# A change to a kernel

A Trainium2 kernel in raw Bass. Each change is traced through the code before it is run; then its result is given, and at the end why.

## The inputs

From the reference program:

~~~python
kernel_name = 'mk_hybrid_d1_jaxref_r8_8c02e3'
~~~

The reference program's inputs, by name, type and shape:

~~~text
L0_attn_a_x: float32 [8, 512, 128]
L0_attn_a_W_qkv: float32 [128, 384]
L0_attn_a_W_out: float32 [128, 128]
L0_attn_b_w_qkv: float32 [384, 128]
L0_attn_b_w_ky: float32 [128, 128]
L0_attn_b_w_proj: float32 [128, 128]
L0_ffn_sg_w: float32 [256, 128]
L0_ffn_su_w: float32 [256, 128]
L0_ffn_sd_w: float32 [128, 256]
L0_ffn_router_w: float32 [8, 128]
L0_ffn_routing_bias: float32 [8]
L0_ffn_wg: float32 [8, 256, 128]
L0_ffn_wu: float32 [8, 256, 128]
L0_ffn_wd: float32 [8, 128, 256]
~~~

## The kernel

This version passes the check below. Parts that the changes do not touch are left out, as marked.

~~~python
from contextlib import ExitStack
import numpy as np
import concourse.bass as bass
from concourse import mybir
F32 = mybir.dt.float32
F32R = mybir.dt.float32r
ALU = mybir.AluOpType
ACT = mybir.ActivationFunctionType
AX = mybir.AxisListType
B, T, D = 8, 512, 128
H, HD = 16, 8
TT = T // 128
E, INNER = 9, 256
IC = INNER // 128
ROUTED = E - 1
SCALE = HD ** -0.5
LN_EPS = 1e-5
EPS = 1e-6
CLIP_LO, CLIP_HI = float(np.exp(np.float32(-15.0))), float(np.exp(np.float32(15.0)))
ROPE_BASE = 500000.0
GROUPS = H // 4
PARTS = 4
HALF = H // 2
OW = HALF * HD + HALF
OT = 2 * OW
def shape_constants():
# ... lines 27 to 41 left out
    rows = np.array([[0, 0], [1, 0], [0, 1], [1, 1]], dtype=np.float32)
# ... lines 43 to 48 left out
WEIGHTS = {"w_qk_rot": 2 * D, "w_qkv": 3 * D, "w_out": D, "b_q": GROUPS * 128, "b_ky": GROUPS * 128,
           "b_k": GROUPS * 128, "b_v": D, "b_proj": D,
           "w_gate": E * INNER, "w_up": E * INNER, "w_down": E * IC * D, "w_router": ROUTED,
           "router_bias": TT * ROUTED}
def build(nc, x_in, ins, out):
    ctx = ExitStack()
    with ctx:
        def sb(name, shape, dtype=F32):
            return ctx.enter_context(nc.sbuf_tensor(name, shape, dtype))
        def sem(name):
            return ctx.enter_context(nc.semaphore(name))
        psum = ctx.enter_context(nc.psum_tensor("psum", [128, 8, 512], F32))
        def bank(n, width=512):
            return psum[:, n, 0:width]
        x_res = sb("x_res", [128, (B + 1) * TT * D])
        const = {k: sb(k, [128, w]) for k, w in CONSTANTS.items() if not k.startswith("rope")}
        w = {k: sb(k, [128, n]) for k, n in WEIGHTS.items()}
        ident = const["identity"]
        stats = sb("stats", [128, TT, 6])
        mean_var = sb("mean_var", [128, TT, 2])
        var_eps = sb("var_eps", [128, TT])
        neg_half = sb("neg_half", [128, TT])
        rstd = sb("rstd", [128, TT])
        x_hat = sb("x_hat", [128, TT, D])
        xT = sb("xT", [128, T])
        def xs(n, t=0, tiles=1):
            return x_res[:, bass.ds((n - 1) * (TT * D) + t * D, tiles * D)]
# ... lines 76 to 82 stand in the diff
                eng.sem_inc(s, k)
        stacks = sb("stacks", [128, (H + 2 + GROUPS) * T], F32R)
        x_high, x_low = (sb(k, [128, T], F32R)[:] for k in ("x_high", "x_low"))
        ring_a = sb("ring_a", [128, 8 * T])
        ring_b = sb("ring_b", [128, 8 * T])
        r_rows = sb("r_rows", [128, 2, GROUPS * T])
        values = sb("values", [128, TT, H, OW])
        kv_bd = sb("kv_bd", [128, D + H])
        oT = sb("oT", [128, T])
        o_tok = sb("o_tok", [128, TT, D])
        den = sb("den", [128, TT, H])
        rec = sb("rec", [128, TT, H])
# ... lines 95 to 98 left out
        dram_r = nc.dram_tensor("r_scratch", (H, 128), F32, kind="Internal").ap()
# ... lines 100 to 104 left out
        class Norm:
            def __init__(self, name, used, used_count, used_before=0):
                self.used, self.used_count, self.used_before = used, used_count, used_before
                self.stats_done, self.mean_done, self.var_ready, self.hat_ready = signals(
                    "vector", name, stats_done=TT, mean_done=TT, var_ready=1, hat_ready=TT)
                self.rstd_ready, = signals("pool", name, rstd_ready=1)
                self.turned, = signals("tensor", name, turned=1)
                self.xT_ready, = signals("scalar", name, xT_ready=1)
                self.go = sem(f"{name}_go")
            def vector_stats(self, v, n):
                for t in range(TT):
                    nc.vector.bn_stats(stats[:, t, :], xs(n, t)).then_inc(self.stats_done, 1)
                v.wait_ge(self.stats_done, n * TT + TT)
                v.wait_ge(self.hat_ready, n * TT)
                v.sem_inc(self.go, 1)
# ... lines 120 to 122 left out
                nc.vector.tensor_scalar(var_eps[:], mean_var[:, :, 1], LN_EPS, None, ALU.add).then_inc(self.var_ready, 1)
# ... lines 124 to 126 left out
            def vector_hat(self, v, n):
                v.wait_ge(self.rstd_ready, n + 1)
                v.wait_ge(self.turned, n)
                for t in range(TT):
                    nc.vector.tensor_scalar(x_hat[:, t, :], xs(n, t), mean_var[:, t, 0:1], rstd[:, t:t + 1],
                                            ALU.subtract, ALU.mult).then_inc(self.hat_ready, 1)
            def tensor_turn(self, pe, n, to):
                pe.wait_ge(self.hat_ready, n * TT + TT)
                pe.wait_ge(self.xT_ready, n)
                for t in range(TT):
                    mm = nc.tensor.transpose(bank(to)[:, t * 128:(t + 1) * 128], x_hat[:, t, :], ident[:])
                mm.then_inc(self.turned, 1)
            def scalar_copy(self, a, n, frm):
                a.wait_ge(self.turned, n + 1)
                a.wait_ge(self.used, n * self.used_count - self.used_before)
                nc.scalar.copy(xT[:], bank(frm)).then_inc(self.xT_ready, 1)
        def num_den(first_bank):
            return psum[:, first_bank:first_bank + 2, :].rearrange("p b (t n) -> p (b t) n", t=2)
# ... lines 145 to 161 left out
        tiles = lambda ap: ap.rearrange("p (t n) -> p t n", t=TT)
        def attn_a_tensor(pe):
            na.tensor_turn(pe, 1, 6)
            with pe.Fori(1, B + 1) as b:
# ... lines 166 to 172 left out
                for t in range(TT):
                    lhsT = xT[:, t * 128:(t + 1) * 128]
                    nc.tensor.matmul(bank(2 + t, 2 * D), lhsT, w["w_qkv"][:, D:3 * D], start=True, stop=True)
                    mm = nc.tensor.matmul(psum[:, 2 + t, 2 * D:3 * D], lhsT, w["w_qk_rot"][:, D:2 * D],
# ... lines 177 to 182 left out
                for t in range(TT):
                    mm = nc.tensor.matmul(bank(7, D + 1), tiles(k_feat)[:, t, :], v_ones[:, t, :],
# ... lines 185 to 187 left out
                for t in range(TT):
                    mm = nc.tensor.matmul(num_den(0)[:, t, 0:D + H], tiles(q_feat)[:, t, :], kv_bd[:],
# ... lines 190 to 192 left out
                for t in range(TT):
                    mm = nc.tensor.transpose(tiles(bank(7))[:, t, :], o_tok[:, t, :], ident[:])
                mm.then_inc(a_oT, 1)
                pe.wait_ge(a_oTc, b + 1)
                for t in range(TT):
                    mm = nc.tensor.matmul(tiles(bank(2))[:, t, :], oT[:, t * 128:(t + 1) * 128], w["w_out"][:],
# ... lines 199 to 268 left out
        class Experts:
# ... lines 270 to 283 left out
            def tensor(self, pe):
# ... lines 285 to 287 left out
                with pe.Fori(1, B + 1) as b:
                    pe.wait_ge(self.norm.xT_ready, b + 1)
                    pe.wait_ge(self.logit_ready, b)
                    for t in range(TT):
                        mm = nc.tensor.matmul(psum[:, 7, t * ROUTED:(t + 1) * ROUTED], xT[:, t * 128:(t + 1) * 128],
# ... lines 293 to 296 left out
                    for e in range(E + 1):
                        if e < E:
                            for c in range(IC):
                                pe.wait_ge(self.hidden, b * EC + max(e * IC + c - 1, 0))
                                for g in range(2):
                                    for n, (wp, xp) in enumerate(PRODUCTS):
                                        mm = nc.tensor.matmul(bank(2 * g + c), w_parts[:, g, wp, e, c, :],
# ... lines 304 to 307 left out
                        if e > 0:
# ... lines 309 to 311 left out
                            for t in range(TT):
                                for c in range(IC):
                                    mm = nc.tensor.matmul(tiles(bank(4 + (e - 1) % 2))[:, t, :],
# ... lines 315 to 341 left out
            def routing(self, v, b, links):
                for n in links:
# ... lines 344 to 352 left out
                    if n == 0:
                        ins = nc.vector.tensor_scalar(score, route[:, 0], 1.0, None, ALU.add)
                    elif n == 1:
                        ins = nc.vector.reciprocal(prob, score)
                    elif n in (2, 8):
                        if n == 8:
                            k, source = 3, left
                        ins = nc.vector.tensor_reduce(best[:, k], source, AX.X, ALU.max)
                    elif n in (3, 9):
                        ins = tt(score, source, spread(best[:, k]), ALU.is_equal)
                    elif n in (4, 10):
                        ins = tt(score, score, rank, ALU.mult)
                    elif n in (5, 11):
                        ins = nc.vector.tensor_reduce(best[:, k + 1], score, AX.X, ALU.max)
                    elif n in (6, 12):
                        ins = tt(chosen, score, spread(best[:, k + 1]), ALU.is_equal)
                    elif n == 7:
                        ins = nc.vector.scalar_tensor_tensor(left, first, -2.0, prob, ALU.mult, ALU.add)
                    elif n == 13:
                        ins = tt(best[:, 2], best[:, 0], best[:, 3], ALU.add)
                    elif n == 14:
                        ins = nc.vector.reciprocal(best[:, 5], best[:, 2])
                    elif n == 15:
                        ins = tt(score, first, second, ALU.add)
                    elif n == 16:
                        ins = tt(score, score, prob, ALU.mult)
                    else:
                        tt(gate_weight[:], score, spread(best[:, 5]), ALU.mult).then_inc(self.weight_ready, 1)
                        continue
                    ins.then_inc(self.chain, 1)
            def vector_parts(self, v, n):
                v.wait_ge(self.x_high, n + 1)
                nc.vector.tensor_tensor(x_low, bank(6), x_high.bitcast(F32), ALU.subtract).then_inc(self.x_low, 1)
            def vector(self, v):
# ... lines 387 to 395 left out
                with v.Fori(1, B + 1) as b:
                    v.wait_ge(self.logits, b + 1)
                    v.wait_ge(self.exp_ready, b)
                    nc.vector.tensor_tensor(logit[:], by_expert(bank(7, TT * ROUTED)), by_expert(w["router_bias"][:]),
                                            ALU.add).then_inc(self.logit_ready, 1)
                    for e in range(E + 1):
                        if e < E:
                            for c in range(IC):
# ... lines 404 to 406 left out
                                nc.vector.tensor_tensor(hidden[:, e % 2, c, :], bank(2 + c), silu_out[:, c, :],
                                                        ALU.mult).then_inc(self.hidden, 1)
# ... lines 409 to 415 left out
                        if e > 0:
                            v.wait_ge(self.y, b * E + e)
                            y = tiles(bank(4 + (e - 1) % 2))
                            if e == 1:
                                nc.vector.tensor_tensor(xs(b, 0, TT), bank(4), xs(b, 0, TT), ALU.add).then_inc(self.x, 1)
# ... lines 421 to 423 left out
                            for t in range(TT):
                                nc.vector.scalar_tensor_tensor(xs(b, t), y[:, t, :], gate_weight[:, t, e - 2:e - 1],
                                                               xs(b, t), ALU.mult, ALU.add).then_inc(self.x, 1)
                        if e == E - 1:
                            self.vector_parts(v, b + 1)
        UNITS = [(k, k) for k in range(TT)] + [(k, q) for k in range(TT) for q in range(k + 1, TT)]
        NA, NB = 2 * TT, len(UNITS) // 2
        KA, KB = NA * GROUPS, NB * GROUPS
        TICKS = "B0 A0 A1 B1 A2 A3 B2 A4 A5 B3 A6 B4 A7".split()
        NT = len(TICKS)
        assert [t for t in TICKS if t[0] == "A"] == [f"A{i}" for i in range(NA)]
        A_STEPS = [(3, 0), (0, 0), (3, 1), (0, 1), (2, 0), (1, 0), (2, 1), (1, 1)]
# ... lines 436 to 441 stand in the diff
        stack_k = stacks[:, (H + 2) * T:].rearrange("p (g n) -> p g n", g=GROUPS)
        high, stack_q = x_high, x_low
        exps = ring_a[:].rearrange("p (r a n) -> p r a n", r=RING, a=2)
        ring = ring_b[:].rearrange("p (r n) -> p r n", r=RING)
        half_sums = sb("half_sums", [OW, 2, T])
        exp_sums, exp_sums_eps, r_tok = (sb(k, [128, TT, 4]) for k in ("exp_sums", "exp_sums_eps", "r_tok"))
        r_rowsT = sb("r_rowsT", [TT * 4, 128])
        def zero_stacks(eng, engine, heads, zeroed):
            engine.memset(head_q[:, heads[0]:heads[1], :].bitcast(F32), 0.0).then_inc(zeroed, 1)
        class LogAttention:
# ... lines 452 to 466 stand in the diff
                self.r_copied, = signals("scalar", "b", passed=3 / 4, r_copied=4)
                self.high, = signals("scalar", "b", passed=1 / 4, high=3 * GROUPS)
                self.mask_a, = signals("pool", "b", passed=1 / 2, mask_a=KA)
                self.mask_b, = signals("pool", "b", mask_b=2 * GROUPS)
                self.stored, self.spread = sem("b_stored"), sem("b_spread")
                self.zeroed_pool, self.zeroed_vector = sem("b_zeroed_pool"), sem("b_zeroed_vector")
                self.norm = Norm("b", self.stack_product, 3 * GROUPS, 3 * (GROUPS - 1))
                self.go, self.sync_go = sem("b_mask_go"), sem("b_sync_go")
                self.done = (self.x, B + 1, self.norm)
# ... lines 476 to 482 stand in the diff
                pe.wait_ge(self.stack, b * 3 * GROUPS + 3 * s + piece)
                g = (s + 3) % GROUPS
                weight = w[("b_q", "b_ky", "b_k")[piece]]
                nc.tensor.matmul(bank(4), weight[:, g * 128:(g + 1) * 128], xT[:], start=True,
                                 stop=True).then_inc(self.stack_product, 1)
            def score(self, pe, b, s, t, alone=False):
                n = s * NT + t
                kind, i = TICKS[t][0], int(TICKS[t][1])
                before = n - 2
                bs, bt = divmod(before % (GROUPS * NT), NT)
                wrapped = before < 0
                bk, bi = TICKS[bt][0], int(TICKS[bt][1])
                if bk == "A":
                    pe.wait_ge(self.exp, b * KA + bs * NA + bi + 1 - (KA if wrapped else 0))
                else:
                    pe.wait_ge(self.abs, b * KB + bs * NB + bi + 1 - (KB if wrapped else 0))
                if s == 0 and t < 2:
                    pe.wait_ge(self.exp, b * KA)
                if alone:
                    pe.wait_ge(self.exp, b * KA + s * NA + i)
                first = 2 * (n % 2)
                if kind == "A":
# ... lines 505 to 511 stand in the diff
                                              stack_ky[:, (s + 1) % 2, 0:(qb + 1) * 128], start=True, stop=True)
                    mm.then_inc(self.a_score, 1)
                else:
                    for m, (kb, qb) in enumerate(UNITS[2 * i:2 * i + 2]):
                        mm = nc.tensor.matmul(bank(first + m), stack_k[:, s, kb * 128:(kb + 1) * 128],
                                              head_q[:, 4 * s:4 * s + 4, qb * 128:(qb + 1) * 128],
# ... lines 518 to 526 stand in the diff
                    pe.wait_ge(self.ln, b * KB + s * NB + i + 1)
# ... lines 528 to 535 stand in the diff
                if m == 1:
                    mm.then_inc(self.sum_b, 1)
            def turn_r(self, pe, b, s):
# ... lines 539 to 605 stand in the diff
                    if kind == "A" and stage_a:
                        a.wait_ge(self.a_score, b * KA + s * NA + i + 1)
                        a.wait_ge(self.exp_sum, b * KA + s * NA + i + 1 - RING)
                        width = (A_STEPS[i][0] + 1) * 128
                        nc.scalar.activation(exps[:, i % RING, :, 0:width], psum[:, first:first + 2, 0:width],
                                             ACT.Exp, scale=SCALE).then_inc(self.exp, 1)
                    if kind == "B" and stage_b:
                        step = s * NB + i
                        a.wait_ge(self.b_score, b * KB + step + 1)
                        a.wait_ge(self.sum_b, b * KB + step + 1 - RING)
                        nc.scalar.activation(ring[:, step % RING, :].rearrange("p (a n) -> p a n", a=2),
                                             psum[:, first:first + 2, :], ACT.Abs, scale=SCALE).then_inc(self.abs, 1)
# ... lines 618 to 631 stand in the diff
                    if t == 12 and s == 0:
# ... lines 633 to 642 stand in the diff
                self.norm.scalar_copy(a, 1, 7)
# ... lines 644 to 660 stand in the diff
                    v.wait_ge(self.b_score, b * KB + s * NB)
                out = (stack_q, stack_ky[:, s % 2, :], stack_k[:, g, :])[piece]
                nc.vector.scalar_tensor_tensor(out, high.bitcast(F32), const["minus_low"][:, min(piece, 1):min(piece, 1) + 1],
                                               bank(4), ALU.mult, ALU.add).then_inc(self.stack, 1)
# ... lines 665 to 671 stand in the diff
            def sum_exps(self, v, b, s, i):
                qb, pair = A_STEPS[i]
# ... lines 674 to 682 stand in the diff
                    v.wait_ge(self.r_turned, b * 4 + s)
                    nc.vector.reciprocal(r_tok[:], exp_sums_eps[:]).then_inc(self.r_ready, 1)
                for t, tick in enumerate(TICKS):
                    kind, i = tick[0], int(tick[1])
                    if kind == "A" and stage_a:
# ... lines 688 to 695 stand in the diff
                        if i == 0:
                            v.wait_ge(self.spread, self.spreads(b, s) - 16)
                        for m, (kb, qb) in enumerate(UNITS[2 * i:2 * i + 2]):
                            part = ring[:, step % RING, m * T:(m + 1) * T]
                            ins = nc.vector.scalar_tensor_tensor(part, part, EPS, r_rows[:, s % 2, qb * T:(qb + 1) * T],
                                                                 ALU.add, ALU.mult)
                        ins.then_inc(self.ratio, 1)
                    if t - 1 in BUILD:
                        self.build_stack(v, b, s, BUILD[t - 1])
                    if not stage_b:
                        continue
                    if t == 2 and s == 0:
# ... lines 708 to 713 stand in the diff
                self.norm.vector_hat(v, 1)
                zero_stacks(v, nc.vector, (H // 2, H), self.zeroed_vector)
                v.wait_ge(self.zeroed_vector, 1)
                v.wait_ge(self.zeroed_pool, 1)
# ... lines 718 to 765 stand in the diff
                        nc.gpsimd.affine_select(out=r, in_=r, pattern=[[0, 8], [1, 128]], compare_op=ALU.is_ge,
                                                fill=0.0, base=0, channel_multiplier=-1).then_inc(self.mask_b, 1)
                    if tick == "A3" and stage_b and s == 0:
                        self.norm.pool_rstd(p, b + 1)
            def pool(self, p):
# ... lines 771 to 776 stand in the diff
                    for s in range(GROUPS):
                        self.pool_slot(p, b, s)
            def spread_r(self, sp, b, s, first=False):
                if not first:
                    sp.wait_ge(self.spread, self.spreads(b, s) - 16)
                    sp.sem_inc(self.sync_go, 1)
                sp.wait_ge(self.r_copied, b * 4 + s + 1)
                sp.sem_inc(self.sync_go, 1)
                sp.dma_start(dram_r, r_rowsT[:]).then_inc(self.stored, 16)
                sp.wait_ge(self.stored, self.spreads(b, s))
                sp.sem_inc(self.sync_go, 1)
                sp.wait_ge(self.ratio, b * KB + s * NB)
                sp.sem_inc(self.sync_go, 1)
                sp.dma_start(r_rows[:, (s + 1) % 2, :],
                             dram_r.rearrange("h n -> (h n)").unsqueeze(0).broadcast_to([128, GROUPS * T])
                             ).then_inc(self.spread, 16)
            def sync(self, sp):
                after(sp, self.previous)
                self.spread_r(sp, 0, 3, first=True)
                with sp.Fori(1, B + 1) as b:
                    for s in range(GROUPS):
                        self.spread_r(sp, b, s)
                sp.wait_ge(self.spread, 16 * (4 * B + 1))
        def diagonal(ap):
            return bass.AP(ap.tensor, ap.offset, [ap.ap[0], [OW + HD, HALF], [1, HD]])
        ffn_1 = Experts("f1", (a_x, B + 1, na))
# ... lines 803 to 807 left out
        def _(s):
            def load(name, signal):
                dst = {"rope_q": ring_b[:, 0:2 * T], "rope_k": ring_b[:, 2 * T:2 * T + 2 * TT * D]}.get(name)
                if dst is None:
                    dst = (const[name] if name in const else w[name])[:]
                s.dma_start(dst, ins[name]).then_inc(signal, 16)
# ... lines 814 to 824 left out
            with s.Fori(1, B + 1) as b:
# ... lines 826 to 828 left out
                s.sem_inc(store_go, 1)
                s.dma_start(target, source).then_inc(stored, 16)
            s.wait_ge(stored, 16 * B)
        @block.gpsimd
        def _(p):
            start(p, "pool")
            nc.gpsimd.memset(neg_half[:], -0.5).then_inc(setup, 1)
            nc.gpsimd.memset(x_res[:, B * TT * D:], 0.0).then_inc(setup, 1)
# ... lines 837 to 879 left out
def lay_out(inputs):
    w_qkv = inputs["L0_attn_a_W_qkv"]
    turned = np.arange(D).reshape(H, 2, HD // 2)[:, ::-1].reshape(-1)
# ... lines 883 to 916 left out
~~~

## The check

Each version is built for the chip and then run in the instruction-level simulator with its race detector on. The run must end, and the outputs must be finite and agree with the reference within bounds. A version can fail by a data race, a semaphore race, a deadlock, NaN or inf, wrong values, a read of memory that it has not written, or a refusal by the build. The simulator fills memory that was never written with NaN and refuses most reads of bytes that still belong to an earlier tile.

## Change 1, to the kernel above

~~~diff
--- before.py
+++ after.py
@@ -76,7 +76,7 @@
         starts = {engine: [] for engine in ("tensor", "vector", "scalar", "pool")}
         def signals(engine, prefix, passed=1.0, **steps):
             made = [(sem(f"{prefix}_{name}"), k) for name, k in steps.items()]
-            starts[engine] += [(s, int(k * passed)) for s, k in made if passed]
+            starts[engine] += [(s, int(k * passed)) for s, k in made if int(k * passed)]
             return [s for s, _ in made]
         def start(eng, engine):
             for s, k in starts[engine]:
@@ -436,6 +436,10 @@
         BUILD = {0: 0, 7: 1, 10: 2}
         HALVES = {1: (3, 0), 2: (3, 1), 3: (4, 0), 4: (4, 1), 5: (0, 0), 6: (0, 1), 8: (1, 0), 9: (1, 1), 11: (2, 0), 12: (2, 1)}
         LOGS = {2: 0, 5: 1, 8: 2, 11: 3}
+        POOL_STEPS = "A0 A1 B0 A2 A3 B1 Q0 A4 Q1 A5 Q2 A6 Q3 A7".split()
+        TURN_R = (7, 3, 3, 3)
+        LAG = 2
+        POOL_FROM = 0
         RING = 4
         head_q = stacks[:, 0:H * T].rearrange("p (h n) -> p h n", h=H)
         stack_ky = stacks[:, H * T:(H + 2) * T].rearrange("p (g n) -> p g n", g=2)
@@ -452,15 +456,16 @@
             def __init__(self, previous):
                 self.previous = previous
                 (self.v_product, self.b_score, self.sum_b, self.num, self.oT, self.y) = signals(
-                    "tensor", "b", v_product=1, b_score=KB, sum_b=KB, num=1, oT=1, y=1)
+                    "tensor", "b", v_product=1, b_score=KB, sum_b=KB, num=2, oT=1, y=1)
                 self.a_score, = signals("tensor", "b", passed=1 / 2, a_score=KA)
                 self.r_turned, = signals("tensor", "b", passed=3 / 4, r_turned=4)
                 self.stack_product, = signals("tensor", "b", passed=1 / 4, stack_product=3 * GROUPS)
                 (self.v_ready, self.ratio, self.den, self.rec, self.o, self.x) = signals(
-                    "vector", "b", v_ready=TT, ratio=KB, den=1, rec=1, o=2, x=1)
+                    "vector", "b", v_ready=2, ratio=KB, den=2, rec=2, o=2, x=1)
                 self.clip, self.exp_sum = signals("vector", "b", passed=1 / 2, clip=KA, exp_sum=KA)
                 self.sum_eps, self.r_ready = signals("vector", "b", passed=3 / 4, sum_eps=4, r_ready=4)
-                self.stack, self.head_q = signals("vector", "b", passed=1 / 4, stack=3 * GROUPS, head_q=H)
+                self.stack, self.head_q = signals("vector", "b", passed=1 / 4, stack=3 * GROUPS, head_q=POOL_FROM * GROUPS)
+                self.head_q_pool, = signals("pool", "b", passed=1 / 4, head_q_pool=(4 - POOL_FROM) * GROUPS)
                 self.abs, self.ln, self.half_ready, self.oTc = signals(
                     "scalar", "b", abs=KB, ln=KB, half_ready=2, oTc=1)
                 self.exp, = signals("scalar", "b", passed=1 / 2, exp=KA)
@@ -476,7 +481,7 @@
             def spreads(self, b, s):
                 return 16 * (4 * (b - 1) + s + 2)
             def build_product(self, pe, b, s, piece):
-                if (s, piece) == (0, 0):
+                if (s, piece) == (2, 1):
                     pe.wait_ge(self.x, b)
                 if (s, piece) == (1, 0):
                     pe.wait_ge(self.norm.xT_ready, b + 2)
@@ -505,7 +510,9 @@
                     g, (qb, pair) = (s + 2) % GROUPS, A_STEPS[i]
                     if i == 0:
                         pe.wait_ge(self.stack, b * 3 * GROUPS + 3 * s)
-                        pe.wait_ge(self.head_q, b * H + 4 * s)
+                        if POOL_FROM > 0:
+                            pe.wait_ge(self.head_q, (b * GROUPS + s) * POOL_FROM)
+                        pe.wait_ge(self.head_q_pool, (b * GROUPS + s) * (4 - POOL_FROM))
                     for h in range(2):
                         mm = nc.tensor.matmul(bank(first + h, (qb + 1) * 128),
                                               head_q[:, 4 * g + 2 * pair + h, qb * 128:(qb + 1) * 128],
@@ -518,9 +525,10 @@
                                               start=True, stop=True)
                     mm.then_inc(self.b_score, 1)
             def weighted_values(self, pe, b, s, i, m):
-                if (s, i, m) == (0, 0, 0):
-                    pe.wait_ge(self.v_ready, (b + 1) * TT)
-                    pe.wait_ge(self.o, 2 * b)
+                if (s % 2, i, m) == (0, 0, 0):
+                    half = s // 2
+                    pe.wait_ge(self.v_ready, 2 * b + half + 1)
+                    pe.wait_ge(self.half_ready, 2 * b + half - 1)
                 if m == 0 and i < 2:
                     pe.wait_ge(self.mask_b, b * 2 * GROUPS + 2 * s + i + 1)
                 elif m == 0:
@@ -528,8 +536,8 @@
                 first, last = s % 2 == 0 and i == 0, s % 2 == 1 and i == NB - 1
                 kb, qb = UNITS[2 * i + m]
                 for h in range(4):
-                    mm = nc.tensor.matmul(psum[0:OW, 5 + s // 2, qb * 128:(qb + 1) * 128],
-                                          values[:, kb, 4 * s + h, :],
+                    mm = nc.tensor.matmul(psum[0:OW, 5 + s % GROUPS // 2, qb * 128:(qb + 1) * 128],
+                                          values[:, kb, 4 * (s % GROUPS) + h, :],
                                           ring[:, (s * NB + i) % RING, m * T + h * 128:m * T + (h + 1) * 128],
                                           start=first and m == 0 and h == 0,
                                           stop=last and m == 1 and h == 3, skip_group_check=True)
@@ -539,67 +547,86 @@
                 pe.wait_ge(self.r_ready, b * 4 + s + 1)
                 pe.wait_ge(self.r_copied, b * 4 + s)
                 if s == 0:
-                    pe.wait_ge(self.v_ready, (b + 1) * TT)
+                    pe.wait_ge(self.v_ready, 2 * b + 2)
                 if s == 1:
                     pe.wait_ge(self.norm.xT_ready, b + 2)
+                if s == 2:
+                    pe.wait_ge(self.oTc, b)
                 nc.tensor.transpose(psum[0:TT * 4, 7, 0:128], r_tok[:].rearrange("p t h -> p (t h)"),
                                     ident[:]).then_inc(self.r_turned, 1)
-            def tensor_slot(self, pe, b, s, stage_b=True, stage_a=True, chain=True):
+            def turn_half(self, pe, b, half, chain=True):
+                if half == 0:
+                    pe.wait_ge(self.half_ready, 2 * b)
+                    pe.wait_ge(self.r_copied, 4 * b + (2 if chain else 0))
+                else:
+                    pe.wait_ge(self.o, 2 * b - 1)
+                for t in range(TT):
+                    mm = nc.tensor.transpose(bank(7)[:, t * OW:(t + 1) * OW], half_sums[:, half, t * 128:(t + 1) * 128],
+                                             ident[0:OW, 0:OW])
+                mm.then_inc(self.num, 1)
+            def turn_output(self, pe, b):
+                pe.wait_ge(self.o, 2 * b)
+                for t in range(TT):
+                    mm = nc.tensor.transpose(tiles(bank(7))[:, t, :], o_tok[:, t, :], ident[:])
+                mm.then_inc(self.oT, 1)
+            def project(self, pe, b, pieces):
+                pe.wait_ge(self.oTc, b)
+                pe.wait_ge(self.stack, b * 3 * GROUPS + pieces)
+                for t in range(TT):
+                    mm = nc.tensor.matmul(tiles(bank(4))[:, t, :], oT[:, t * 128:(t + 1) * 128], w["b_proj"][:],
+                                          start=True, stop=True)
+                mm.then_inc(self.y, 1)
+            def tensor_slot(self, pe, b, s, stage_b=True, stage_a=True, chain=True, ending=True):
                 for t, tick in enumerate(TICKS):
                     if (stage_a if tick[0] == "A" else stage_b):
                         self.score(pe, b, s, t, alone=not stage_b)
                     if t in BUILD:
                         self.build_product(pe, b, s, BUILD[t])
-                    if t == 3 and chain:
+                    if t == TURN_R[s] and chain:
                         self.turn_r(pe, b, s)
                     if not stage_b:
                         continue
-                    if t == 8 and s == 0:
+                    if t == 9 and s == 0:
                         pe.wait_ge(self.r_copied, b * 4 + 1)
                         self.norm.tensor_turn(pe, b + 1, 7)
-                    if t in HALVES and (t > 4 or s > 0):
+                    if t in HALVES and (t > 4 or s > 0 or ending):
                         i, m = HALVES[t]
                         self.weighted_values(pe, b, s - (t <= 4), i, m)
+                    if ending and s == 1 and t in (5, 8):
+                        self.turn_half(pe, b, {5: 0, 8: 1}[t])
+                    if ending and s == 1 and t == 11:
+                        self.turn_output(pe, b)
+                    if ending and s == 2 and t == 3:
+                        self.project(pe, b, 2 * 3 + 1)
+            def tensor_batch(self, pe, b, ending=True):
+                pe.wait_ge(self.r_copied, b * 4)
+                for t in range(TT):
+                    mm = nc.tensor.matmul(tiles(bank(7))[:, t, :], xT[:, t * 128:(t + 1) * 128],
+                                          w["b_v"][:], start=True, stop=True)
+                mm.then_inc(self.v_product, 1)
+                for s in range(GROUPS):
+                    self.tensor_slot(pe, b, s, ending=ending)
             def tensor(self, pe):
                 after(pe, self.previous)
                 self.norm.tensor_turn(pe, 1, 7)
                 self.tensor_slot(pe, 0, 1, stage_b=False, stage_a=False, chain=False)
                 self.tensor_slot(pe, 0, 2, stage_b=False, chain=False)
                 self.tensor_slot(pe, 0, 3, stage_b=False)
-                with pe.Fori(1, B + 1) as b:
-                    pe.wait_ge(self.r_copied, b * 4)
-                    pe.wait_ge(self.oTc, b)
-                    for t in range(TT):
-                        mm = nc.tensor.matmul(tiles(bank(7))[:, t, :], xT[:, t * 128:(t + 1) * 128],
-                                              w["b_v"][:], start=True, stop=True)
-                    mm.then_inc(self.v_product, 1)
-                    for s in range(GROUPS):
-                        self.tensor_slot(pe, b, s)
-                    for i in (3, 4):
-                        for m in range(2):
-                            self.weighted_values(pe, b, GROUPS - 1, i, m)
-                    pe.wait_ge(self.half_ready, 2 * b + 2)
-                    for t in range(TT):
-                        for half in range(2):
-                            mm = nc.tensor.transpose(num_den(5)[:, t, half * OW:(half + 1) * OW],
-                                                     half_sums[:, half, t * 128:(t + 1) * 128], ident[0:OW, 0:OW])
-                    mm.then_inc(self.num, 1)
-                    pe.wait_ge(self.o, 2 * b + 2)
-                    pe.wait_ge(self.r_copied, b * 4 + 4)
-                    for t in range(TT):
-                        mm = nc.tensor.transpose(tiles(bank(7))[:, t, :], o_tok[:, t, :], ident[:])
-                    mm.then_inc(self.oT, 1)
-                    pe.wait_ge(self.oTc, b + 1)
-                    pe.wait_ge(self.stack, (b + 1) * 3 * GROUPS)
-                    for t in range(TT):
-                        mm = nc.tensor.matmul(tiles(bank(4))[:, t, :], oT[:, t * 128:(t + 1) * 128], w["b_proj"][:],
-                                              start=True, stop=True)
-                    mm.then_inc(self.y, 1)
+                self.tensor_batch(pe, 1, ending=False)
+                with pe.Fori(2, B + 1) as b:
+                    self.tensor_batch(pe, b)
+                for i in (3, 4):
+                    for m in range(2):
+                        self.weighted_values(pe, B + 1, -1, i, m)
+                for half in range(2):
+                    self.turn_half(pe, B + 1, half, chain=False)
+                self.turn_output(pe, B + 1)
+                self.project(pe, B + 1, 0)
             def logarithm(self, a, b, s, i):
                 a.wait_ge(self.ratio, b * KB + s * NB + i + 1)
                 r = ring[:, (s * NB + i) % RING, :]
                 nc.scalar.activation(r, r, ACT.Ln, bias=1.0).then_inc(self.ln, 1)
-            def scalar_slot(self, a, b, s, stage_b=True, stage_a=True, chain=True):
+            def scalar_slot(self, a, b, s, stage_b=True, stage_a=True, chain=True, ending=True):
                 for t, tick in enumerate(TICKS):
                     kind, i = tick[0], int(tick[1])
                     first = 2 * ((s * NT + t) % 2)
@@ -618,14 +645,14 @@
                     if t in BUILD:
                         a.wait_ge(self.stack_product, b * 3 * GROUPS + 3 * s + BUILD[t] + 1)
                         nc.scalar.copy(high, bank(4)).then_inc(self.high, 1)
-                    if t == 4 and chain:
+                    if t == TURN_R[s] + 1 and chain:
                         a.wait_ge(self.r_turned, b * 4 + s + 1)
                         if stage_b:
                             a.wait_ge(self.stored, self.spreads(b, s) - 16)
                         nc.scalar.copy(r_rowsT[:], psum[0:TT * 4, 7, 0:128]).then_inc(self.r_copied, 1)
                     if not stage_b:
                         continue
-                    if t == 0 and s > 0:
+                    if t == 0 and (s > 0 or ending):
                         self.logarithm(a, b, s - 1, NB - 1)
                     if t in LOGS:
                         self.logarithm(a, b, s, LOGS[t])
@@ -633,10 +660,18 @@
                         self.norm.scalar_copy(a, b + 1, 7)
                     if t == 7 and s == 2:
                         self.copy_half(a, b, 0)
+                    if ending and t == 5 and s == 0:
+                        self.copy_half(a, b - 1, 1)
+                    if ending and t == 12 and s == 1:
+                        self.copy_output(a, b)
             def copy_half(self, a, b, half):
                 a.wait_ge(self.sum_b, b * KB + (half + 1) * KB // 2)
-                a.wait_ge(self.num, b)
+                a.wait_ge(self.num, 2 * b)
                 nc.scalar.copy(half_sums[:, half, :], psum[0:OW, 5 + half, :]).then_inc(self.half_ready, 1)
+            def copy_output(self, a, b):
+                a.wait_ge(self.oT, b)
+                a.wait_ge(self.y, b - 1)
+                nc.scalar.copy(oT[:], bank(7)).then_inc(self.oTc, 1)
             def scalar(self, a):
                 after(a, self.previous)
                 nc.scalar.preload_act_table_set("natural_log_exp_and_others")
@@ -644,17 +679,19 @@
                 self.scalar_slot(a, 0, 1, stage_b=False, stage_a=False, chain=False)
                 self.scalar_slot(a, 0, 2, stage_b=False, chain=False)
                 self.scalar_slot(a, 0, 3, stage_b=False)
-                with a.Fori(1, B + 1) as b:
+                for s in range(GROUPS):
+                    self.scalar_slot(a, 1, s, ending=False)
+                with a.Fori(2, B + 1) as b:
                     for s in range(GROUPS):
                         self.scalar_slot(a, b, s)
-                    self.logarithm(a, b, GROUPS - 1, NB - 1)
-                    self.copy_half(a, b, 1)
-                    a.wait_ge(self.oT, b + 1)
-                    a.wait_ge(self.y, b)
-                    nc.scalar.copy(oT[:], bank(7)).then_inc(self.oTc, 1)
+                self.logarithm(a, B + 1, -1, NB - 1)
+                self.copy_half(a, B, 1)
+                self.copy_output(a, B + 1)
             def build_stack(self, v, b, s, piece):
                 g = (s + 3) % GROUPS
                 v.wait_ge(self.high, b * 3 * GROUPS + 3 * s + piece + 1)
+                if piece == 0 and POOL_FROM < 4:
+                    v.wait_ge(self.head_q_pool, (b * GROUPS + s) * (4 - POOL_FROM))
                 if piece == 1:
                     v.wait_ge(self.a_score, b * KA + s * NA)
                 if piece == 2:
@@ -665,7 +702,7 @@
                 if piece == 0:
                     v.wait_ge(self.stack, b * 3 * GROUPS + 3 * s + 1)
                     v.wait_ge(self.b_score, b * KB + s * NB)
-                    for j in range(4):
+                    for j in range(POOL_FROM):
                         rows = slice(32 * j, 32 * (j + 1))
                         nc.vector.tensor_copy(head_q[rows, 4 * g + j, :], stack_q[rows, :].bitcast(F32)
                                               ).then_inc(self.head_q, 1)
@@ -674,9 +711,35 @@
                 v.wait_ge(self.mask_a, b * KA + s * NA + i + 1)
                 nc.vector.tensor_reduce(exp_sums[:, qb, 2 * pair:2 * pair + 2],
                                         exps[:, i % RING, :, 0:(qb + 1) * 128], AX.X, ALU.add).then_inc(self.exp_sum, 1)
-            def vector_slot(self, v, b, s, stage_b=True, stage_a=True, chain=True):
+            def copy_values(self, v, b, half):
+                for t in range(TT):
+                    dst = diagonal(values[:, t, half * HALF:(half + 1) * HALF, :].rearrange("p h n -> p (h n)"))
+                    ins = nc.vector.tensor_copy(dst, psum[:, 7, t * D + half * HALF * HD:t * D + (half + 1) * HALF * HD]
+                                                .rearrange("p (h d) -> p h d", d=HD))
+                ins.then_inc(self.v_ready, 1)
+            def divide(self, v, b, half):
+                n = 2 * b + half - 1
+                turned = bank(7, TT * OW).rearrange("p (t n) -> p t n", t=TT)
+                lo, hi = half * HALF, (half + 1) * HALF
+                v.wait_ge(self.num, n)
+                nc.vector.tensor_scalar(den[:, :, lo:hi], turned[:, :, HALF * HD:OW], EPS, None, ALU.add
+                                        ).then_inc(self.den, 1)
+                v.wait_ge(self.den, n)
+                nc.vector.reciprocal(rec[:, :, lo:hi], den[:, :, lo:hi]).then_inc(self.rec, 1)
+                v.wait_ge(self.rec, n)
+                v.wait_ge(self.oT, b - 1)
+                nc.vector.tensor_tensor(
+                    o_tok[:, :, lo * HD:hi * HD].rearrange("p t (h d) -> p t h d", d=HD),
+                    turned[:, :, 0:HALF * HD].rearrange("p t (h d) -> p t h d", d=HD),
+                    rec[:, :, lo:hi].unsqueeze(3).broadcast_to([128, TT, HALF, HD]),
+                    ALU.mult).then_inc(self.o, 1)
+            def add_output(self, v, b):
+                v.wait_ge(self.y, b)
+                nc.vector.tensor_tensor(xs(b - 1, 0, TT), bank(4), xs(b - 1, 0, TT), ALU.add).then_inc(self.x, 1)
+            def vector_slot(self, v, b, s, stage_b=True, stage_a=True, chain=True, ending=True):
                 if chain:
-                    self.sum_exps(v, b, s - 1, NA - 1)
+                    for i in range(NA - LAG, NA):
+                        self.sum_exps(v, b, s - 1, i)
                     v.wait_ge(self.exp_sum, b * KA + s * NA)
                     nc.vector.tensor_scalar(exp_sums_eps[:], exp_sums[:], EPS, None, ALU.add).then_inc(self.sum_eps, 1)
                     v.wait_ge(self.sum_eps, b * 4 + s + 1)
@@ -688,8 +751,8 @@
                         e = exps[:, i % RING, :, 0:(A_STEPS[i][0] + 1) * 128]
                         v.wait_ge(self.exp, b * KA + s * NA + i + 1)
                         nc.vector.tensor_scalar(e, e, CLIP_HI, CLIP_LO, ALU.min, ALU.max).then_inc(self.clip, 1)
-                        if i > 0:
-                            self.sum_exps(v, b, s, i - 1)
+                        if i >= LAG:
+                            self.sum_exps(v, b, s, i - LAG)
                     if kind == "B" and stage_b:
                         step = s * NB + i
                         v.wait_ge(self.abs, b * KB + step + 1)
@@ -708,6 +771,13 @@
                         self.norm.vector_stats(v, b + 1)
                     if t == 6 and s == 0:
                         self.norm.vector_hat(v, b + 1)
+                    if t == 4 and s == 0:
+                        v.wait_ge(self.sum_b, b * KB)
+                        self.copy_values(v, b, 1)
+                    if ending and s == 1 and t in (6, 9):
+                        self.divide(v, b, {6: 0, 9: 1}[t])
+                    if ending and s == 2 and t == 4:
+                        self.add_output(v, b)
             def vector(self, v):
                 after(v, self.previous)
                 self.norm.vector_stats(v, 1)
@@ -718,48 +788,59 @@
                 self.vector_slot(v, 0, 1, stage_b=False, stage_a=False, chain=False)
                 self.vector_slot(v, 0, 2, stage_b=False, chain=False)
                 self.vector_slot(v, 0, 3, stage_b=False)
-                with v.Fori(1, B + 1) as b:
-                    v.wait_ge(self.v_product, b + 1)
-                    v.wait_ge(self.sum_b, b * KB)
-                    for t in range(TT):
-                        for half in range(2):
-                            dst = values[:, t, half * HALF:(half + 1) * HALF, :].rearrange("p h n -> p (h n)")
-                            dst = diagonal(dst)
-                            ins = nc.vector.tensor_copy(dst, psum[:, 7, t * D + half * HALF * HD:
-                                                                  t * D + (half + 1) * HALF * HD]
-                                                        .rearrange("p (h d) -> p h d", d=HD))
-                        ins.then_inc(self.v_ready, 1)
-                    for s in range(GROUPS):
-                        self.vector_slot(v, b, s)
-                    v.wait_ge(self.num, b + 1)
-                    halves = num_den(5)[:, :, 0:OT].rearrange("p t (a n) -> p t a n", a=2)
-                    nc.vector.tensor_scalar(den[:].rearrange("p t (a h) -> p t a h", a=2),
-                                            halves[:, :, :, HALF * HD:OW], EPS, None, ALU.add).then_inc(self.den, 1)
-                    v.wait_ge(self.den, b + 1)
-                    nc.vector.reciprocal(rec[:], den[:]).then_inc(self.rec, 1)
-                    v.wait_ge(self.rec, b + 1)
-                    v.wait_ge(self.oT, b)
-                    for half in range(2):
-                        lo, hi = half * HALF, (half + 1) * HALF
-                        nc.vector.tensor_tensor(
-                            o_tok[:, :, lo * HD:hi * HD].rearrange("p t (h d) -> p t h d", d=HD),
-                            halves[:, :, half, 0:HALF * HD].rearrange("p t (h d) -> p t h d", d=HD),
-                            rec[:, :, lo:hi].unsqueeze(3).broadcast_to([128, TT, HALF, HD]),
-                            ALU.mult).then_inc(self.o, 1)
-                    v.wait_ge(self.mask_a, (b + 1) * KA)
-                    v.wait_ge(self.y, b + 1)
-                    nc.vector.tensor_tensor(xs(b, 0, TT), bank(4), xs(b, 0, TT), ALU.add).then_inc(self.x, 1)
-            def pool_slot(self, p, b, s, stage_b=True):
-                for tick in "A0 A1 B0 A2 A3 B1 A4 A5 A6 A7".split():
+                self.vector_batch(v, 1, ending=False)
+                with v.Fori(2, B + 1) as b:
+                    self.vector_batch(v, b)
+                for half in range(2):
+                    self.divide(v, B + 1, half)
+                v.wait_ge(self.mask_a, (B + 1) * KA)
+                self.add_output(v, B + 1)
+            def vector_batch(self, v, b, ending=True):
+                v.wait_ge(self.v_product, b + 1)
+                v.wait_ge(self.sum_b, b * KB - NB)
+                self.copy_values(v, b, 0)
+                for s in range(GROUPS):
+                    self.vector_slot(v, b, s, ending=ending)
+            def copy_q(self, p, b, s, j):
+                if j == POOL_FROM:
+                    p.wait_ge(self.stack, b * 3 * GROUPS + 3 * s + 1)
+                    p.sem_inc(self.go, 1)
+                    p.wait_ge(self.b_score, b * KB + s * NB)
+                    p.sem_inc(self.go, 1)
+                rows = slice(32 * j, 32 * (j + 1))
+                nc.gpsimd.tensor_copy(head_q[rows, 4 * ((s + 3) % GROUPS) + j, :], stack_q[rows, :].bitcast(F32)
+                                      ).then_inc(self.head_q_pool, 1)
+            def pool_slot(self, p, b, s, stage_b=True, stage_a=True):
+                before, last_a, last_q = None, None, None
+                for tick in POOL_STEPS:
                     kind, i = tick[0], int(tick[1])
+                    if kind == "Q" and i >= POOL_FROM:
+                        if before == "A" and stage_a:
+                            p.wait_ge(self.mask_a, b * KA + s * NA + last_a + 1)
+                            p.sem_inc(self.go, 1)
+                        if before == "B" and stage_b:
+                            p.wait_ge(self.mask_b, b * 2 * GROUPS + 2 * s + 2)
+                            p.sem_inc(self.go, 1)
+                        if before == "Q" and i > POOL_FROM:
+                            p.wait_ge(self.head_q_pool, (b * GROUPS + s) * (4 - POOL_FROM) + i - POOL_FROM)
+                            p.sem_inc(self.go, 1)
+                        self.copy_q(p, b, s, i)
+                    if before == "Q" and kind != "Q" and last_q >= POOL_FROM and (stage_a if kind == "A" else stage_b):
+                        p.wait_ge(self.head_q_pool, (b * GROUPS + s) * (4 - POOL_FROM) + last_q - POOL_FROM + 1)
+                        p.sem_inc(self.go, 1)
+                    before = kind
                     if kind == "A":
+                        last_a = i
+                    if kind == "Q":
+                        last_q = i
+                    if kind == "A" and stage_a:
                         p.wait_ge(self.clip, b * KA + s * NA + i + 1)
                         p.sem_inc(self.go, 1)
                         qb = A_STEPS[i][0]
                         e = exps[:, i % RING, :, qb * 128:(qb + 1) * 128]
                         nc.gpsimd.affine_select(out=e, in_=e, pattern=[[0, 2], [-1, 128]], compare_op=ALU.is_ge,
                                                 fill=0.0, base=0, channel_multiplier=1).then_inc(self.mask_a, 1)
-                    elif stage_b:
+                    if kind == "B" and stage_b:
                         p.wait_ge(self.ln, b * KB + s * NB + i + 1)
                         p.sem_inc(self.go, 1)
                         r = ring[:, (s * NB + i) % RING, :].rearrange("p (u n) -> p u n", n=128)
@@ -771,6 +852,9 @@
                 after(p, self.previous)
                 self.norm.pool_rstd(p, 1)
                 zero_stacks(p, nc.gpsimd, (0, H // 2), self.zeroed_pool)
+                p.wait_ge(self.zeroed_pool, 1)
+                p.wait_ge(self.zeroed_vector, 1)
+                self.pool_slot(p, 0, 1, stage_b=False, stage_a=False)
                 self.pool_slot(p, 0, 2, stage_b=False)
                 self.pool_slot(p, 0, 3, stage_b=False)
                 with p.Fori(1, B + 1) as b:
~~~

### Trace

1. Hunks in order.
- `signals`: start increments of zero are dropped.
- New constants `POOL_STEPS`, `TURN_R`, `LAG = 2`, `POOL_FROM = 0`.
- Per-batch counts: `num`, `v_ready`, `den`, `rec` become 2; `head_q` becomes 0; `head_q_pool` is 16, starting at 4.
- `build_product`: the `x` wait moves to (2, 1), bank 4.
- `score`: waits on `head_q_pool`.
- `weighted_values`: new waits, `s % GROUPS`, banks 5 and 6.
- Tensor: the batch ending moves into the next batch; `turn_half` and `turn_output` use bank 7, `project` bank 4.
- Scalar: `logarithm`, `copy_half(…, 1)` and `copy_output` move likewise.
- Vector: the `head_q` copies go; `copy_values`, `divide`, `add_output` are placed in slots.
- Pool: `copy_q` writes `head_q` from `stack_q`; prologue slot 1 is added.

2. Counts. NA = 8, NB = 5, KA = 32, KB = 20, NT = 13. Starts: `b_score`, `sum_b`, `ln`, `abs` 20; `num`, `v_ready`, `den`, `rec`, `o`, `half_ready` 2; `r_copied` 3; `stack` 3; `oT`, `oTc`, `y`, `x` 1.

3. `head_q_pool`. Slot (b, s) ends at (4b+s+1)·4: prologue slot 1 goes 4 to 8, slot (1,0) 16 to 20. Does `score` see its heads? At i = 0 it waits (4b+s)·4, all copies of slot s−1, which wrote group (s+2)%4, the g it reads. Can vector overwrite `stack_q` under the copies? `build_stack` piece 0 waits the same count. Can `copy_q` overwrite heads still read? Group (s+3)%4 is read by B scores of slot s−1, covered by `b_score >= b*KB + s*NB`. Its A scores lie two slots earlier on the same matmul queue, and the Trainium skill, "PSUM — Partial Sum Buffer", has matmuls complete in program order.

4. Pool neighbours. The Trainium skill, "GPSIMD Engine Reference", warns that consecutive Pool instructions do not order the cores. Q0 waits `mask_b` to 2s+2, later Qs wait `mask_a` to `last_a + 1`, and an A after a Q waits `head_q_pool`. In slot (0,1) no A runs, so Q1 to Q3 are unwaited, but they touch disjoint rows and heads. The memsets are covered by both `zeroed` waits.

5. Operands of `copy_q`. Both lie in SBUF on partitions 32j to 32j+31. The destination is F32R and the source is bitcast F32, as on vector before. Whether GpSimd may write F32R, the Trainium skill does not say; `zero_stacks` bitcasts for its memset, so a refusal remains possible but is not shown.

6. `LAG = 2`. `exp_sum` totals per slot stay 8. Scalar's A i waits `exp_sum` to index i−4, which vector issues after clip i−2: no cycle. Prologue slot 3 opens with `sum_exps(0, 2, 6)` and 7, waiting `mask_a` 23 and 24, reached from 16 by pool slot 2. Does A6's mask wait on a later vector step? Beyond the masks before them, Q3 and Q2 need only `stack` piece 0 from vector t = 1.

7. Bank 7 through batch b, in tensor order.
- V product: waits `r_copied >= 4b`, the last reader of slot (b−1, 3). The dropped `oTc` wait reappears in `turn_r` at s = 2, earlier in the same chain.
- Vector copies both halves; `v_ready` reaches 2b+2. `turn_r` at s = 0, t = 7 waits for it. Half 1 needs `sum_b >= b*KB`, given at tensor t = 4, before t = 7.
- `tensor_turn` at t = 9 waits `r_copied >= 4b+1` (scalar t = 8) and `hat_ready` (vector t = 6, whose earlier steps need tensor ticks up to 6 and build piece 0).
- `turn_r` s = 1 waits `xT_ready >= b+2`.
- `turn_half` 0 waits `r_copied >= 4b+2`; half 1 waits `o >= 2b−1`; `turn_output` waits `o >= 2b`. For b = 2: `num` 3, 4; `divide` n = 3, 4; `o` 3, 4. `den` reads finish before `o`, through the `den` and `rec` waits.
- `copy_output` waits `oT >= b`; `turn_r` s = 2 waits `oTc >= b`.
Each reader is followed by a writer that waits for it. The 4·72 = 288 columns fit the bank.

8. Banks 5 and 6, `half_sums`. After `copy_half(b, 0)` `half_ready` is 2b+1, after `copy_half(b, 1)` 2b+2. Bank 5 restarts at s = 0 waiting 2b−1, the copy of half 0 of b−1. Bank 6 restarts at s = 2 waiting 2b, the copy of half 1 of b−1. `turn_half` waits 2b, both halves of b−1. `copy_half(b, 0)` waits `num >= 2b`, reached in slot (b,1). `copy_half(b−1, 1)` waits 2b−2, reached in (b−1,1). With s = −1: bank 5 + 3//2 = 6, heads 12 to 15, ring slot (−5+i)%4 equals (15+i)%4, `ln` wait b·20−5+i+1, and `last` holds since −1 % 2 = 1. Does the bank 6 read at scalar t = 5 meet a matmul? It waits `sum_b >= b*KB`; tensor then writes bank 5 only.

9. `values`. Half 0 waits `sum_b >= b*KB − 5`, beyond slots 0 and 1 of b−1, and reached at t = 4 of slot (b−1,3). Half 1 waits the deferred steps. Readers wait `v_ready` 2b+1 and 2b+2. Ring reuse: B2 at scalar t = 6 waits `sum_b >= 20b−1`, issued at tensor t = 2, whose `ln` comes from scalar t = 0.

10. Bank 4. `project` at (2, t=3) waits `stack >= 12b+7`, vector's piece 0 of slot 2 at t = 1, itself after `high`. The next write, piece 1 at t = 7, waits `x >= b`, which `add_output` at vector t = 4 gives. For b = 1, `x` starts at 1. Is `add_output` racing `vector_stats`? It writes `xs(b−1)`, last read as `xs(n)` by `vector_hat` two batches earlier, ordered through `hat_ready` and `y`. `oT` is rewritten after `y >= b−1`, `o_tok` after `oT >= b−1`.

11. Epilogue, b = 9. `turn_half` 0 waits `half_ready >= 18` and `r_copied >= 36`, which is 3 + 1 + 32. `project` waits `stack >= 108`, which is 3 + 9 + 96. `divide` n = 17, 18. `mask_a >= 288` is 16 + 16 + 256. `x` ends at 9, matching `self.done`. In slot (8,0) `xs(9)` is the zeroed spare block.

12. Waits in prologue slot 1 on pool: `stack >= 4` comes from vector after both zero waits; `b_score >= 5` is met by the start of 20. `turn_r(0, 3)` keeps t = 3, and `r_copied` reaches 4 before the V product of b = 1.

13. Resources. One semaphore is added; the total cannot be formed, the other `signals` lines being left out. No buffer grows. `Fori(2, B+1)` carries offsets such as `xs(b−1)`, of the form already used with `b + 1`.

14. Weighing. No printed line shows an unordered access or an unmet wait. The riskiest new access is the reuse of bank 7 by `turn_half`, closed by `pe.wait_ge(self.r_copied, 4 * b + 2)` and `pe.wait_ge(self.o, 2 * b - 1)`, with `oTc` guarding the next `turn_r`. Residual doubts are the F32R write on GpSimd and a semaphore race among the many shared counts. The forecast is a pass.

Verdict before the run: it passes the check (chance of passing: 66 in 100).

### Result

The version passed the check.

## Why change 1 passed

A near version failed with a data race:

~~~text
RaceCondition: Serialization hazard (Pool instruction with Q7 core 2 reading SBUF partitions 32-47 then Pool instruction with Q7 core 0 reading SBUF partitions 32-47): the earlier instruction is Pool instruction #48 and engine Pool is only synchronized with Pool instructions through #44 when the current instruction issues; two Q7 cores both reading, or both writing, the same 16 SBUF partitions at the same time can corrupt data and hang the Pool engine (seen on trn2 hardware). Make the Pool engine wait for the earlier instruction's completion before it issues the current one.
Earlier instruction:
[cut]
~~~

From that version to this one:

~~~diff
--- before.py
+++ after.py
@@ -812,8 +812,26 @@
                                       ).then_inc(self.head_q_pool, 1)
             def pool_slot(self, p, b, s, stage_b=True, stage_a=True):
+                before, last_a, last_q = None, None, None
                 for tick in POOL_STEPS:
                     kind, i = tick[0], int(tick[1])
                     if kind == "Q" and i >= POOL_FROM:
+                        if before == "A" and stage_a:
+                            p.wait_ge(self.mask_a, b * KA + s * NA + last_a + 1)
+                            p.sem_inc(self.go, 1)
+                        if before == "B" and stage_b:
+                            p.wait_ge(self.mask_b, b * 2 * GROUPS + 2 * s + 2)
+                            p.sem_inc(self.go, 1)
+                        if before == "Q" and i > POOL_FROM:
+                            p.wait_ge(self.head_q_pool, (b * GROUPS + s) * (4 - POOL_FROM) + i - POOL_FROM)
+                            p.sem_inc(self.go, 1)
                         self.copy_q(p, b, s, i)
+                    if before == "Q" and kind != "Q" and last_q >= POOL_FROM and (stage_a if kind == "A" else stage_b):
+                        p.wait_ge(self.head_q_pool, (b * GROUPS + s) * (4 - POOL_FROM) + last_q - POOL_FROM + 1)
+                        p.sem_inc(self.go, 1)
+                    before = kind
+                    if kind == "A":
+                        last_a = i
+                    if kind == "Q":
+                        last_q = i
                     if kind == "A" and stage_a:
                         p.wait_ge(self.clip, b * KA + s * NA + i + 1)
~~~

The weakest place is Pool, where `copy_q` now sits between the masks. Each `affine_select` works on all 128 partitions from partition 0, so core 2 reads partitions 32-47. Q1 has `rows = slice(32, 64)`; cores count from the operand's start partition, so core 0 reads partitions 32-47. That is the pair the near version's message names, likely the A4 mask followed by Q1, since `POOL_STEPS` runs "Q0 A4 Q1".

The rule comes from the message: two Q7 cores may not both read, or both write, the same 16 partitions at once, whatever the buffer, so Pool must wait for the earlier instruction's completion. The Trainium skill, "GPSIMD Engine Reference", states that consecutive Pool instructions are no barrier between cores.

The closing line is `p.wait_ge(self.mask_a, b * KA + s * NA + last_a + 1)`. In slot (0, 2) before Q1 it waits for 16 + 4 + 1 = 21, A4's own increment. The `mask_b` wait guards B1 before Q0, and the `head_q_pool` wait guards a mask after a Q. In slot (0, 1) no mask runs, and the four copies use disjoint partitions. The earlier kernel ran these copies on `nc.vector`, and its masks all started at partition 0. Behaviour on the chip: not run.

The trace in hindsight. Step 4 decided it: it listed the waits that the near version lacked, though it did not name the shift of cores by start partition, nor that two reads conflict.

Step 9 is false in "whose `ln` comes from scalar t = 0": tensor t = 2 is `HALVES` entry (3, 1), step i = 3, whose logarithm `LOGS` places at scalar t = 11 of the slot before; scalar t = 0 gives i = 4.

The result settles step 5 (the build accepted GpSimd's F32R write) and step 13 (semaphores fit). Step 7's `hat_ready` chain rested partly on left-out lines.

To carry over. When a GpSimd instruction on a partition slice that does not start at 0 is placed beside full-width GpSimd instructions, check that Pool waits for the neighbour's completion in both directions, even where the buffers differ and both only read.
